# A change to a kernel

A Trainium2 kernel in raw Bass. Each change is traced through the code before it is run; then its result is given, and at the end why.

## The inputs

The reference program's inputs, by name, type and shape:

~~~text
L0_attn_input_states: float32 [2, 512, 512]
L0_attn_in_proj_w: float32 [18560, 512]
L0_attn_conv_w: float32 [10240, 1, 4]
L0_attn_conv_b: float32 [10240]
L0_attn_dt_bias: float32 [128]
L0_attn_A_log: float32 [128]
L0_attn_D: float32 [128]
L0_attn_norm_w: float32 [8192]
L0_attn_out_w: float32 [512, 8192]
L0_ffn_w1: float32 [1376, 512]
L0_ffn_w3: float32 [1376, 512]
L0_ffn_w2: float32 [512, 1376]
L0_ffn_lora_A1: float32 [16, 512]
L0_ffn_lora_B1: float32 [1376, 16]
L0_ffn_lora_A3: float32 [16, 512]
L0_ffn_lora_B3: float32 [1376, 16]
L0_ffn_lora_A2: float32 [16, 1376]
L0_ffn_lora_B2: float32 [512, 16]
~~~

## The kernel

This version passes the check below. Parts that the changes do not touch are left out, as marked.

~~~python
from contextlib import ExitStack
import concourse.bass as bass
from concourse import mybir
F32 = mybir.dt.float32
F32R = mybir.dt.float32r
ALU = mybir.AluOpType
ACT = mybir.ActivationFunctionType
P = 128
BATCH, SEQ, HID = 2, 512, 512
TOK = BATCH * SEQ
KT = HID // P
HEADS, HDIM, GROUPS = 128, 64, 8
GH = HEADS // GROUPS
GCH = GH * HDIM
CT = GCH // P
INTER = HEADS * HDIM
CHUNKS = TOK // P
SEQ_CHUNKS = SEQ // P
TILES = CT + 2
# ... lines 20 to 22 left out
FFN = 1376
FT = -(-FFN // P)
FLAST = FFN - (FT - 1) * P
RANK = 16
LORA_SCALE = 32.0 / 16.0
EPS = 1e-5
QUARTERS = 4
QH = GH // QUARTERS
RING = 2
PIECE = KT * P
GATE_PIECES = KT * GCH // PIECE
WPIECES = GATE_PIECES + CT
QV = 2
# ... lines 36 to 41 stand in the diff
LN_AT, ECUM_AT, TURN_COLS_AT, COLS_AT, FIRST_GAPS_AT = 1, (5, 7), (8, 10, 12, 14), (9, 11, 13, 15), 16
DT_AT, GAPS_TILE, SCORES_TILE = (1, 2), 7, 8
W_AT = [1 + w for w in range(GATE_PIECES)] + [1 + GATE_PIECES + w * 3 // 2 for w in range(CT)]
STACK = 3 * 2 * RANK
LA_COLS = KT * STACK + 2
NPAR = TILES * TAPS + TILES + CT
# ... lines 48 to 67 left out
def rows_of(m):
    return P if m < FT - 1 else FLAST
def build(nc, x_in, wx_in, w_in, wdt_in, par_in, dt_bias_in, a_log_in, d_in,
          w1_in, w3_in, w2_in, la_in, lb_in, l2_in, out):
    rows_dram = nc.dram_tensor("cum_scratch", (CHUNKS, HEADS, P), F32, kind="Internal").ap()
    cols_dram = nc.dram_tensor("cols_scratch", (GROUPS, P, 4 * CHUNKS * GH), F32, kind="Internal").ap()
    cdec_dram = nc.dram_tensor("cdec_scratch", (HEADS, CHUNKS), F32, kind="Internal").ap()
    with ExitStack() as ctx:
        def sb(name, shape, dt=F32):
            return ctx.enter_context(nc.sbuf_tensor(name, shape, dt))
        def sem(name):
            return ctx.enter_context(nc.semaphore(name))
        x_h, x_l = sb("x_h", [P, KT, TOK], F32R), sb("x_l", [P, KT, TOK], F32R)
# ... lines 81 to 84 left out
        raw = sb("raw", [P, 2 * RING, PIECE])
        raw_x, raw_w = raw[:, 0:RING, :], raw[:, RING:2 * RING, :]
        par = sb("par", [P, NPAR])
        acc = sb("acc", [P, CHUNKS, HID])
        ident = sb("ident", [P, P])
        causal = sb("causal", [P, P])
        minus_half = sb("minus_half", [P, 1])
        one = sb("one", [P, 1])
        cdecT = sb("cdecT", [P, CHUNKS])
        eps = sb("eps", [P, 1])
        stats = sb("stats", [P, CHUNKS, 6])
        moments = sb("moments", [P, CHUNKS, 2])
        inv_std = sb("inv_std", [P, CHUNKS])
# ... lines 98 to 100 left out
        x_ch = sb("x_ch", [P, CT, TOK])
# ... lines 102 to 106 left out
        decay = sb("decay", [P, GH, P])
        skip = sb("skip", [P, 2, GCH])
# ... lines 109 to 114 left out
        state = sb("state", [P, GCH])
# ... lines 116 to 121 stand in the diff
        w_raw = ([raw_w[:, n, :] for n in range(RING)] + [t[:, h * 512:(h + 1) * 512] for t in (xw, state) for h in range(2)]
                 + [skip[:, a, h * 512:(h + 1) * 512] for a in range(2) for h in range(2)]
# ... lines 124 to 130 stand in the diff
        sigz = y
        dtT, elastT, ecumT, ncumT = [x_ch[:, k, :] for k in range(4, 8)]
        colsT = [t[:, seq(b)] for t in (xw, state) for b in range(BATCH)]
        fw_h, fw_l = [w[:, :, :].rearrange("p k (a n) -> p (k a) n", a=2) for w in (wg_h, wg_l)]
        hid_h, hid_l = [w[:, :, :].rearrange("p (s a) n -> p s (a n)", a=2) for w in (ow_h, ow_l)]
        hidden = [x_ch[:, m, :] for m in range(CT)] + [skip[:, 0, :], skip[:, 1, :], y[:, :]]
# ... lines 137 to 141 left out
        lb_raw = lora[0:STACK, LA_COLS:LA_COLS + FFN]
        la_h, la_l = fw_h[:, FSPLIT - 1, 0:KT * STACK], fw_l[:, FSPLIT - 1, 0:KT * STACK]
        lb = [t[0:STACK, k, 0:rows_of(m)] for m, (t, k) in enumerate([(gT_h, k) for k in range(CT)]
                                                                      + [(gT_l, k) for k in range(FT - CT)])]
        low = [w[0:STACK, :, :].rearrange("p s n -> p (s n)") for w in (wx_h, wx_l)]
        a2 = [(skip[0:RANK, 1, :], y[0:RANK, :])[m // CT][:, (m % CT) * P:(m % CT) * P + rows_of(m)] for m in range(FT)]
        b2T = state[0:RANK, 512:1024]
# ... lines 149 to 164 stand in the diff
        cum0_loaded = sem("cum0_loaded")
        f_loaded = [sem(f"f_loaded{i}") for i in range(FRAW)]
        w2_loaded = [sem(f"w2_loaded{i}") for i in range(FT)]
# ... lines 168 to 170 left out
        const_ready = sem("const_ready")
# ... lines 172 to 178 stand in the diff
        x_h_ready = sem("x_h_ready")
        x_l_ready = sem("x_l_ready")
# ... lines 181 to 186 left out
        wx_l_ready = sem("wx_l_ready")
        w_h_ready = sem("w_h_ready")
        w_l_ready = sem("w_l_ready")
# ... lines 190 to 207 left out
        y_psum = sem("y_psum")
# ... lines 209 to 223 left out
        gT_l_ready = sem("gT_l_ready")
        o_psum = sem("o_psum")
        acc_ready = sem("acc_ready")
        la_h_ready = sem("la_h_ready")
        la_l_ready = sem("la_l_ready")
        lb_scaled = sem("lb_scaled")
        lb_h_ready = sem("lb_h_ready")
        lb_l_ready = sem("lb_l_ready")
        low_psum = sem("low_psum")
        low_h_ready = sem("low_h_ready")
        low_l_ready = sem("low_l_ready")
        b2_scaled = sem("b2_scaled")
        lora_psum = sem("lora_psum")
        merged = sem("merged")
        fw_h_ready = sem("fw_h_ready")
        fw_l_ready = sem("fw_l_ready")
# ... lines 240 to 243 left out
        hidden_ready = sem("hidden_ready")
# ... lines 245 to 253 left out
            return sum(1 for q in range(c) if q % SEQ_CHUNKS > 0)
# ... lines 255 to 262 stand in the diff
            return ap.rearrange("p (h d) -> p h d", h=ap.shape[1] // HDIM)
        def spread(ap, n):
            return ap.unsqueeze(2).broadcast_to([ap.shape[0], ap.shape[1], n])
# ... lines 266 to 274 left out
        def _(sp):
# ... lines 276 to 281 left out
            def load_cols(g):
                sp.dma_start(cols[:, :, :, :].rearrange("p k c h -> p (k c h)"), cols_dram[g]).then_inc(cols_loaded, 16)
                rows = cdec_dram.rearrange("(g h) c -> g (h c)", g=GROUPS)[g]
                sp.dma_start(cdec[:, :, :].rearrange("p h c -> p (h c)"),
                             rows.unsqueeze(0).broadcast_to([P, GH * CHUNKS])).then_inc(cols_loaded, 16)
                sp.dma_start(d_row[:, :], d_in[g].unsqueeze(0).broadcast_to([P, GH])).then_inc(cols_loaded, 16)
            def load_cum0(g):
                sp.dma_start(cum0[:, :], cols_dram[g, :, 0:GH]).then_inc(cum0_loaded, 16)
            def store_rows(b):
# ... lines 291 to 300 stand in the diff
                if c == 1:
# ... lines 302 to 315 left out
            def stream(g, t):
                if t + RING < TILES:
                    sp.wait_ge(wx_l_ready, g * TILES + t + 2)
                    load_wx(g, t + RING)
# ... lines 320 to 325 stand in the diff
                    for t in range(RING):
                        load_wx(following, t)
                    sp.wait_ge(w_l_ready, g * WPIECES + WPIECES)
                    for w in range(RING):
                        load_w(following, w)
# ... lines 331 to 342 stand in the diff
                    sp.wait_ge(g_ready, g * CHUNKS + CHUNKS)
                    for w in range(RING + 2, RING + 8):
                        load_w(following, w)
                    load_cols(following)
                    sp.wait_ge(sq_ready, g * CHUNKS + CHUNKS)
                    for w in range(RING + 8, RING + 10):
                        load_w(following, w)
                    sp.wait_ge(gT_psum, g * (2 * CHUNKS) + 2 * CHUNKS)
                    for w in range(RING + 10, WIDLE):
                        load_w(following, w)
            for t in range(TILES):
                stream(0, t)
                if t == 4:
# ... lines 356 to 359 left out
                    sp.dma_start(cdec_dram, cdecT[:, :]).then_inc(cdec_stored, 16)
# ... lines 361 to 367 stand in the diff
                        n = k * BATCH + b
                        sp.wait_ge(cols_out, n + 1)
                        dst = cols_dram.rearrange("g p (k b n) -> p g k b n", k=4, b=BATCH)[:, :, k, b, :]
                        sp.dma_start(dst, colsT[n % 4].rearrange("p (g n) -> p g n", g=GROUPS)).then_inc(cols_stored[n % 4], 16)
# ... lines 372 to 375 left out
            with sp.Fori(0, GROUPS - 1) as g:
                scan(g, g + 1)
                for t in range(TILES):
                    stream(g + 1, t)
# ... lines 380 to 393 stand in the diff
            sp.dma_start(b2T, l2_in[:, 0:HID]).then_inc(lora2_loaded, 16)
            sp.dma_start(skip[0:RANK, 1, :], l2_in[:, HID:HID + GCH]).then_inc(lora2_loaded, 16)
            sp.dma_start(y[0:RANK, 0:FFN - GCH], l2_in[:, HID + GCH:HID + FFN]).then_inc(lora2_loaded, 16)
            for m in range(FT):
                sp.dma_start(w2_raw[m][0:rows_of(m), :], w2_in[0:rows_of(m), m, :]).then_inc(w2_loaded[m], 16)
            for p in range(FRAW, 2 * FT):
                sp.wait_ge(fw_l_ready, p - FRAW + 1)
# ... lines 401 to 407 left out
        def _(pool):
# ... lines 409 to 411 left out
            pool.memset(minus_half[:, :], -0.5).then_inc(pool_step, 1)
            pool.memset(eps[:, :], EPS).then_inc(pool_step, 1)
            pool.wait_ge(pool_step, 5)
            pool.affine_select(out=ident[:, :], in_=ident[:, :], compare_op=ALU.not_equal, fill=1.0, base=0,
# ... lines 416 to 421 stand in the diff
                pool.tensor_tensor(wx_l[:, s, :], raw_x[:, s, :], wx_h[:, s, :].bitcast(F32),
                                   ALU.subtract).then_inc(wx_l_ready, 1)
            def w_low(g, w):
                pool.wait_ge(w_h_ready, g * WPIECES + w + 1)
                if w >= GATE_PIECES:
                    n = NORM0 + w - GATE_PIECES
                    pool.tensor_tensor(w_raw[w], w_raw[w], par[:, n:n + 1].broadcast_to([P, PIECE]),
                                       ALU.mult).then_inc(ow_scaled, 1)
                    pool.wait_ge(ow_scaled, g * CT + w - GATE_PIECES + 1)
                dst, src = w_part(w, wg_l, ow_l), w_part(w, wg_h, ow_h)
                pool.tensor_tensor(dst, w_raw[w], src.bitcast(F32), ALU.subtract).then_inc(w_l_ready, 1)
            def skip_of(g, c):
# ... lines 434 to 440 stand in the diff
                pool.wait_ge(par_loaded, g * 16 + 16)
                for n in range(HALVES):
                    if n % BATCH == 1 and n // BATCH + RING < TILES:
                        wx_low(g, n // BATCH + RING)
                    if n in W_AT:
                        w_low(g, W_AT.index(n))
            def scan(g, last):
                pool.wait_ge(cols_loaded, g * 48 + 48)
                skip_of(g, 0)
                for c in range(CHUNKS):
                    if c + 1 < CHUNKS:
                        skip_of(g, c + 1)
                    pool.wait_ge(sq_ready, g * CHUNKS + c + 1)
                    if c >= 2:
                        pool.wait_ge(acc_ready, g * CHUNKS + c - 1)
                    pool.tensor_tensor(mean_sq[:, c % 2:c % 2 + 1], ssq[:, c % 2:c % 2 + 1], eps[:, :],
                                       ALU.add).then_inc(mean_ready, 1)
# ... lines 458 to 463 stand in the diff
            with pool.Fori(0, GROUPS - 1) as g:
# ... lines 465 to 484 stand in the diff
                pool.tensor_tensor(fw_l[0:r, s, :], w2_raw[m][0:r, :], fw_h[0:r, s, :].bitcast(F32),
# ... lines 486 to 497 stand in the diff
                if t < 0:
                    act.wait_ge(wx_loaded[s], 16)
                elif s == wx_slot(-1):
                    act.wait_ge(wx_loaded[s], g * (16 * TILES // RING) + 16 * ((t + 1) // RING) + 16)
                else:
                    act.wait_ge(wx_loaded[s], g * (16 * TILES // RING) + 16 * (t // RING) + 16)
                if t >= RING:
                    act.wait_ge(proj_ready, g * HALVES + BATCH * (t - RING + 1))
                act.activation(wx_h[:, s, :], raw_x[:, s, :], ACT.Copy).then_inc(wx_h_ready, 1)
            def w_high(g, w):
                act.wait_ge(w_loaded[w], g * 16 + 16)
                if w < GATE_PIECES:
                    last = act.activation(w_part(w, wg_h, ow_h), w_raw[w], ACT.Copy)
                else:
# ... lines 512 to 521 stand in the diff
            wx_high(0, 0)
            act.wait_ge(small_loaded, 32)
            for b in range(BATCH):
                act.wait_ge(dt_psum, b + 1)
                act.activation(absz[:, seq(b)], dt_bank[b][:, :], ACT.Abs, bias=dt_bias[:, :]).then_inc(act_head, 1)
# ... lines 527 to 533 left out
            def head(n):
# ... lines 535 to 547 left out
                if n in COLS_AT:
# ... lines 549 to 551 left out
                    for b in range(BATCH):
# ... lines 553 to 556 left out
                        src = xt[b][:, :].rearrange("p (c g h) -> p g c h", c=SEQ_CHUNKS, g=GROUPS)
# ... lines 558 to 564 left out
            def tap_of(g, n):
# ... lines 566 to 569 left out
                act.activation(conv[:, n % 4, :], conv_bank[n % 4][:, :], ACT.Identity,
                               bias=par[:, CONV_B0 + t:CONV_B0 + t + 1],
# ... lines 572 to 577 left out
            def copy_x(g, c):
# ... lines 579 to 581 left out
                for h in range(2):
                    last = act.activation(skip[:, c % 2, half(h)], xt[h][:, :], ACT.Copy)
                last.then_inc(x_copied, 1)
            def copy_b(g, c):
                act.wait_ge(cb_psum, g * CHUNKS + c + 1)
# ... lines 587 to 596 stand in the diff
            def exp_of(g, c):
                for q in range(QUARTERS):
                    act.wait_ge(gap_act, (g * CHUNKS + c) * QUARTERS + q + 1)
                    act.wait_ge(gap_dve, (g * CHUNKS + c) * QUARTERS + q + 1)
                    d = decay[:, q * QH:(q + 1) * QH, :]
# ... lines 602 to 635 left out
            def scan(g, last):
                for c in range(CHUNKS):
                    if c + 1 < CHUNKS:
                        copy_x(g, c + 1)
                        copy_b(g, c + 1)
                    act.wait_ge(g_ready, g * CHUNKS + c + 1)
                    if c >= 2:
                        act.wait_ge(mean_ready, g * CHUNKS + c - 1)
                    act.activation(sg[:, :], y[:, :], ACT.Square, scale=GCH ** -0.5,
                                   accum_out=ssq[:, c % 2:c % 2 + 1]).then_inc(sq_ready, 1)
                    gT_high(g, c)
                    if not last and c >= CHUNKS - RING:
                        wx_high(g, TILES + c - CHUNKS + RING)
                    if c + 1 < CHUNKS or not last:
                        gaps_of(g, c + 1)
# ... lines 651 to 656 stand in the diff
                convolve(g + 1)
            scan(GROUPS - 1, True)
            act.wait_ge(lora_loaded, 32)
            act.wait_ge(gate_psum, GROUPS * CHUNKS)
            act.activation(la_h, la_raw, ACT.Copy).then_inc(la_h_ready, 1)
            act.activation(lb_raw, lb_raw, ACT.Copy, scale=LORA_SCALE).then_inc(lb_scaled, 1)
            def fw_high(p):
                n = KT * rows_of(p // 2)
                act.wait_ge(f_loaded[p % FRAW], 16 * (p // FRAW) + 16)
                if p == FSPLIT - 1:
                    act.wait_ge(low_psum, 2 * BATCH - 2)
                if p >= FSPLIT:
                    act.wait_ge(h_psum, (p - FSPLIT) // 2 * BATCH + BATCH)
                act.activation(fw_h[:, p % FSPLIT, 0:n], raw[:, p % FRAW, 0:n], ACT.Copy).then_inc(fw_h_ready, 1)
            def hid_high(m):
# ... lines 672 to 675 left out
                act.activation(hid_h[0:r, m % FHID, :], hidden[m][0:r, :], ACT.Copy).then_inc(hid_h_ready, 1)
            def w2_high(m):
                r, p = rows_of(m), 2 * FT + m
                if m < FSPLIT:
                    act.wait_ge(h_psum, (p - FSPLIT) // 2 * BATCH + BATCH)
                else:
# ... lines 682 to 706 stand in the diff
                    act.wait_ge(h_psum, n + 1)
                    if n >= 2:
                        act.wait_ge(hidden_ready, n - 1)
                    act.activation(silu1[0:r, b, :], proj[b][0:r, :], ACT.Silu).then_inc(h_silu, 1)
                if m + 2 < FT:
                    fw_high(2 * m + 4)
# ... lines 713 to 715 left out
                if m >= FT - 2:
                    w2_high(m - FT + 2)
            for m in range(FT):
                if m >= 2:
                    w2_high(m)
                if m >= FHID:
# ... lines 722 to 751 stand in the diff
                ins.then_inc(dve_head, 1)
# ... lines 753 to 789 left out
            def prepare_x(g, c):
                dve.wait_ge(xt_ready, g * CHUNKS + c + 1)
                for h in range(2):
                    last = dve.tensor_tensor(per_head(xdt[:, c % 2, half(h)]), per_head(xt[h][:, :]),
                                             spread(cols[:, DT, c, h * 8:h * 8 + 8], HDIM), ALU.mult)
                last.then_inc(xdt_ready, 1)
            def prepare_xw(g, c):
# ... lines 797 to 801 left out
                last = dve.tensor_tensor(per_head(xw[:, :]), per_head(xdt[:, c % 2, :]),
                                         spread(cols[:, ELAST, c, :], HDIM), ALU.mult)
                last.then_inc(xw_ready, 1)
            def prepare_cb(g, c):
# ... lines 806 to 815 stand in the diff
                    last.then_inc(gap_dve, 1)
            def prepare_scores(g, c):
                dve.wait_ge(cb_ready, g * CHUNKS + c + 1)
                for q in range(QUARTERS):
                    dve.wait_ge(exp_ready, (g * CHUNKS + c) * QUARTERS + q + 1)
                    d = decay[:, q * QH:(q + 1) * QH, :]
                    dve.tensor_tensor(d, d, cb[:, c % 2, :].unsqueeze(1).broadcast_to([P, QH, P]),
                                      ALU.mult).then_inc(score_ready, 1)
            def scale_across(g, c):
# ... lines 825 to 827 left out
                for h in range(2):
                    last = dve.tensor_tensor(per_head(proj[h][:, :]), per_head(proj[h][:, :]),
# ... lines 830 to 841 stand in the diff
                fade_state(g, c)
                dve.wait_ge(y_sum, g * CHUNKS + c + 1)
                if c % SEQ_CHUNKS > 0:
                    dve.wait_ge(z_ready, g * NINTER + n_inter(c) + 1)
                    for h in range(2):
                        last = dve.tensor_tensor(y[:, half(h)], y[:, half(h)], proj[h][:, :], ALU.add)
# ... lines 848 to 858 left out
            def advance_state(g, c):
# ... lines 860 to 865 left out
                for h in range(2):
                    if fade:
                        last = dve.tensor_tensor(state[:, half(h)], state[:, half(h)], xt[h][:, :], ALU.add)
# ... lines 869 to 882 left out
            def convolve(g, scores_tile, beside=None):
# ... lines 884 to 904 left out
                dve.wait_ge(w_l_ready, g * WPIECES + WPIECES)
# ... lines 906 to 908 left out
            def scan(g, last):
                for c in range(CHUNKS):
# ... lines 911 to 916 stand in the diff
                    if c + 1 < CHUNKS or not last:
                        prepare_gaps(g, c + 1)
                    if c + 1 < CHUNKS:
# ... lines 920 to 942 stand in the diff
                dve.wait_ge(w2_loaded[m], 16)
                w = w2_raw[m][0:r, :]
                dve.tensor_tensor(w, w, (cbb, ob)[m % 2][0:r, :], ALU.add).then_inc(merged, 1)
            def hid_low(m):
                r = rows_of(m)
# ... lines 948 to 961 left out
            for c in range(CHUNKS):
                dve.wait_ge(f_psum, c + 1)
                dve.tensor_tensor(acc[:, c, :], bank[c][:, :], acc[:, c, :], ALU.add).then_inc(result_ready, 1)
        @block.tensor
        def _(pe):
            def split_product(dst, terms, more=False):
                for k, (wh, wl, xh, xl) in enumerate(terms):
                    pe.matmul(dst, wh, xh, start=(k == 0), stop=False)
# ... lines 970 to 995 stand in the diff
                k = TURN_COLS_AT.index(n)
# ... lines 997 to 1035 left out
            def inside(g, c):
# ... lines 1037 to 1041 left out
                for h in range(GH):
                    if h % QH == 0:
# ... lines 1044 to 1050 stand in the diff
                pe.wait_ge(state_ready, g * NSTATE + n_state(c))
                pe.wait_ge(sg_ready, g * CHUNKS + c + 1)
                for h in range(2):
                    last = pe.matmul(proj[h][:, :], bcT[:, 1, tok(c)], state[:, half(h)], start=True, stop=True)
                last.then_inc(z_psum, 1)
            def new_state(g, c):
# ... lines 1057 to 1061 left out
                for h in range(2):
                    last = pe.matmul(xt[h][:, :], b_tok[:, c % 2, :], xw[:, half(h)], start=True, stop=True)
                last.then_inc(st_psum, 1)
            def turn_g(g, c):
                pe.wait_ge(g_ready, g * CHUNKS + c + 1)
                for h in range(2):
# ... lines 1068 to 1078 stand in the diff
            def project_in(g, n):
                t, b = n // BATCH, n % BATCH
                if b == 0:
                    pe.wait_ge(wx_l_ready, g * TILES + t + 2)
# ... lines 1083 to 1085 left out
            def convolve(g, first, beside=None):
# ... lines 1087 to 1090 left out
                    if beside:
                        beside(n)
# ... lines 1093 to 1099 stand in the diff
                    if c + 1 < CHUNKS:
                        turn_x(g, c + 1)
                        match(g, c + 1)
                    if c > 0:
                        inside(g, c)
                        across(g, c)
                    if c == 0:
# ... lines 1107 to 1171 stand in the diff
    import numpy as np
# ... lines 1173 to 1204 left out
    lb = np.concatenate([a["ffn_lora_B1"].T, a["ffn_lora_B3"].T] * 3, axis=0)
# ... lines 1206 to 1229 left out
~~~

## The check

Each version is built for the chip and then run in the instruction-level simulator with its race detector on. The run must end, and the outputs must be finite and agree with the reference within bounds. A version can fail by a data race, a semaphore race, a deadlock, NaN or inf, wrong values, a read of memory that it has not written, or a refusal by the build. The simulator fills memory that was never written with NaN and refuses most reads of bytes that still belong to an earlier tile. The race detector takes semaphore waits and drains, with what follows from them, as order. Queue order serves between TensorE's matmuls and transposes, except in the row-tile case below; on another engine it does not order a compute instruction's write after an earlier compute instruction's read, whatever the distance. It also counts as data races, when nothing orders them, two engines on one PSUM bank and 32-partition quadrant, reads included; two matmuls from different row tiles of one tiling mode into one bank and quadrant; and two Pool instructions in which different Q7 cores both read or both write the same 16 partitions, the cores being counted from each operand's start partition. A wait on an engine's compute instruction covers its earlier compute instructions. Most reads of SBUF or PSUM bytes last written under another tensor's name are refused, padding included.

## Change 1, to the kernel above

~~~diff
--- before.py
+++ after.py
@@ -36,6 +36,7 @@
 FRAW = 4
 FSPLIT = 8
 FHID = 4
+FLATE = 3
 CB_AT, COPY_AT, SCORES_AT = 8, 11, 13
 SILU_LAG = 3
 EARLY = 2
@@ -116,6 +117,8 @@
         ssq = sb("ssq", [P, 2])
         mean_sq = sb("mean_sq", [P, 2])
         rstd = sb("rstd", [P, 2])
+        def tok(c):
+            return slice(c * P, (c + 1) * P)
         def seq(b):
             return slice(b * SEQ, (b + 1) * SEQ)
         conv = xdt[:, :, :].rearrange("p a (b n) -> p (a b) n", b=2)
@@ -124,7 +127,10 @@
                  + [t[:, h * 512:(h + 1) * 512] for t in (sg, y) for h in range(2)])
         WIDLE = len(w_raw)
         w_raw = w_raw + [raw_w[:, n, :] for n in range(WPIECES - WIDLE)]
-        xn = skip[:, 0, :].rearrange("p (a n) -> p a n", a=2)
+        def xn(k, c):
+            if k == 0:
+                return skip[:, 0, (c % 2) * HID:(c % 2 + 1) * HID].rearrange("p (k t) -> p k t", k=KT)
+            return x_ch[:, 0:KT, tok(c)]
         absz = lnp = decay[:, 0:8, :].rearrange("p h t -> p (h t)")
         expz = fix = decay[:, 8:16, :].rearrange("p h t -> p (h t)")
         onep = dA = sg
@@ -149,16 +155,17 @@
         bank = [ctx.enter_context(nc.psum_tensor(f"bank{i}", [P, 512], F32)) for i in range(8)]
         proj, xt, yb, cbb, ob = bank[0:2], bank[2:4], bank[4:6], bank[6], bank[7]
         conv_bank = proj + yb
-        ln_bank = xt + yb
         dt_bank = (cbb, ob)
-        low_bank = proj
+        low_bank = yb
+        def norm_bank(k, c):
+            return (xt + yb)[c % 4] if k == 0 else ob if c < CHUNKS - 2 else (cbb, yb[1])[c - CHUNKS + 2]
         x_loaded = [sem(f"x_loaded{i}") for i in range(CHUNKS)]
         small_loaded = sem("small_loaded")
         wx_loaded = [sem(f"wx_loaded{i}") for i in range(RING)]
         w_loaded = [sem(f"w_loaded{i}") for i in range(WPIECES)]
         par_loaded = sem("par_loaded")
         cols_loaded = sem("cols_loaded")
-        decay_loaded = sem("decay_loaded")
+        decay_loaded = [sem(f"decay_loaded{q}") for q in range(QUARTERS)]
         rows_stored = sem("rows_stored")
         cdec_stored = sem("cdec_stored")
         cols_stored = [sem(f"cols_stored{i}") for i in range(2 * BATCH)]
@@ -172,7 +179,7 @@
         pool_step = sem("pool_step")
         stats_ready = sem("stats_ready")
         moments_ready = sem("moments_ready")
-        std_ready = sem("std_ready")
+        var_ready = sem("var_ready")
         inv_ready = sem("inv_ready")
         xn_ready = sem("xn_ready")
         xnT_psum = sem("xnT_psum")
@@ -255,8 +262,6 @@
         def n_fade(c):
             return sum(1 for q in range(c) if 0 < q % SEQ_CHUNKS < SEQ_CHUNKS - 1)
         NSTATE, NINTER, NFADE = n_state(CHUNKS), n_inter(CHUNKS), n_fade(CHUNKS)
-        def tok(c):
-            return slice(c * P, (c + 1) * P)
         def half(h):
             return slice(h * 512, (h + 1) * 512)
         def per_head(ap):
@@ -291,10 +296,10 @@
                 cs = slice(b * SEQ_CHUNKS, (b + 1) * SEQ_CHUNKS)
                 sp.dma_start(rows_dram[cs].rearrange("c h t -> h c t"),
                              ncumT[:, seq(b)].rearrange("p (c t) -> p c t", c=SEQ_CHUNKS)).then_inc(rows_stored, 16)
-            def load_decay(g, c):
-                rows = rows_dram[c].rearrange("(g h) t -> g (h t)", g=GROUPS)[g]
-                sp.dma_start(decay[:, :, :].rearrange("p h t -> p (h t)"),
-                             rows.unsqueeze(0).broadcast_to([P, GH * P])).then_inc(decay_loaded, 16)
+            def load_decay(g, c, q):
+                rows = rows_dram[c].rearrange("(n h) t -> n (h t)", h=QH)[g * QUARTERS + q]
+                sp.dma_start(decay[:, q * QH:(q + 1) * QH, :].rearrange("p h t -> p (h t)"),
+                             rows.unsqueeze(0).broadcast_to([P, QH * P])).then_inc(decay_loaded[q], 16)
             x_t = x_in.rearrange("(c p) n -> c p n", p=P)
             for c in range(CHUNKS):
                 sp.dma_start(acc[:, c, :], x_t[c]).then_inc(x_loaded[c], 16)
@@ -320,6 +325,10 @@
                 if WIDLE + t < WPIECES:
                     sp.wait_ge(w_l_ready, g * WPIECES + t + 1)
                     load_w(g, WIDLE + t)
+            def load_f(p):
+                n = KT * rows_of(p // 2)
+                src = (w1_in, w3_in)[p % 2][:, (p // 2) * PIECE:(p // 2) * PIECE + n]
+                sp.dma_start(raw[:, p % FRAW, 0:n], src).then_inc(f_loaded[p % FRAW], 16)
             def scan(g, following):
                 if following is not None:
                     sp.wait_ge(wx_l_ready, g * TILES + TILES + 1)
@@ -331,12 +340,18 @@
                     sp.wait_ge(x_ready, g * HALVES + HALVES)
                     load_cum0(following)
                     load_par(following)
+                else:
+                    sp.wait_ge(wx_l_ready, GROUPS * TILES + 1)
+                    sp.wait_ge(w_l_ready, GROUPS * WPIECES)
+                    for p in range(FRAW):
+                        load_f(p)
                 for c in range(CHUNKS):
-                    sp.wait_ge(y_psum, g * CHUNKS + c + 1)
-                    if c + 1 < CHUNKS:
-                        load_decay(g, c + 1)
-                    elif following is not None:
-                        load_decay(following, 0)
+                    for q in range(QUARTERS):
+                        sp.wait_ge(y_psum, (g * CHUNKS + c) * QUARTERS + q + 1)
+                        if c + 1 < CHUNKS:
+                            load_decay(g, c + 1, q)
+                        elif following is not None:
+                            load_decay(following, 0, q)
                 if following is not None:
                     for w in range(RING, RING + 2):
                         load_w(following, w)
@@ -361,7 +376,8 @@
                     for w in range(RING + 8, WIDLE):
                         load_w(0, w)
                     sp.wait_ge(rows_stored, 16 * BATCH)
-                    load_decay(0, 0)
+                    for q in range(QUARTERS):
+                        load_decay(0, 0, q)
                 if t >= TILES - 4:
                     k = t - TILES + 4
                     for b in range(BATCH):
@@ -380,14 +396,6 @@
             scan(GROUPS - 1, None)
             sp.dma_start(lora[:, 0:LA_COLS], la_in).then_inc(lora_loaded, 16)
             sp.dma_start(lb_raw, lb_in).then_inc(lora_loaded, 16)
-            def load_f(p):
-                n = KT * rows_of(p // 2)
-                src = (w1_in, w3_in)[p % 2][:, (p // 2) * PIECE:(p // 2) * PIECE + n]
-                sp.dma_start(raw[:, p % FRAW, 0:n], src).then_inc(f_loaded[p % FRAW], 16)
-            sp.wait_ge(wx_l_ready, GROUPS * TILES + 1)
-            sp.wait_ge(w_l_ready, GROUPS * WPIECES)
-            for p in range(FRAW):
-                load_f(p)
             sp.wait_ge(g_ready, GROUPS * CHUNKS)
             sp.wait_ge(sq_ready, GROUPS * CHUNKS)
             sp.wait_ge(gT_psum, GROUPS * CHUNKS * 2)
@@ -416,6 +424,12 @@
                                pattern=[[-1, P]], channel_multiplier=1).then_inc(const_ready, 1)
             pool.affine_select(out=causal[:, :], in_=causal[:, :], compare_op=ALU.is_ge, fill=0.0, base=0,
                                pattern=[[1, P]], channel_multiplier=-1).then_inc(const_ready, 1)
+            def norm_inverse(k, c):
+                n = k * CHUNKS + c
+                pool.wait_ge(moments_ready, n + 1)
+                pool.tensor_tensor(inv_std[:, c:c + 1], moments[:, c, 1:2], eps[:, :], ALU.add).then_inc(var_ready, 1)
+                pool.wait_ge(var_ready, n + 1)
+                pool.tensor_tensor(inv_std[:, c:c + 1], inv_std[:, c:c + 1], minus_half[:, :], ALU.pow).then_inc(inv_ready, 1)
             def wx_low(g, t):
                 pool.wait_ge(wx_h_ready, g * TILES + t + 2)
                 s = wx_slot(t)
@@ -434,7 +448,10 @@
                 pool.wait_ge(x_copied, g * CHUNKS + c + 1)
                 s = per_head(skip[:, c % 2, :])
                 pool.tensor_tensor(s, s, spread(d_row[:, :], HDIM), ALU.mult).then_inc(skip_ready, 1)
-            wx_low(0, -1)
+            for c in range(CHUNKS):
+                norm_inverse(0, c)
+                if c == 5:
+                    wx_low(0, -1)
             wx_low(0, 0)
             wx_low(0, 1)
             def weights(g):
@@ -458,6 +475,8 @@
                     pool.wait_ge(mean_ready, g * CHUNKS + c + 1)
                     pool.tensor_tensor(rstd[:, c % 2:c % 2 + 1], mean_sq[:, c % 2:c % 2 + 1], minus_half[:, :],
                                        ALU.pow).then_inc(rstd_ready, 1)
+                    if last and c > 0:
+                        norm_inverse(1, c - 1)
                     if not last and c >= CHUNKS - RING:
                         wx_low(g, TILES + c - CHUNKS + RING)
             weights(0)
@@ -465,20 +484,25 @@
                 scan(g, False)
                 weights(g + 1)
             scan(GROUPS - 1, True)
+            norm_inverse(1, CHUNKS - 1)
             pool.wait_ge(la_h_ready, 1)
             pool.tensor_tensor(la_l, la_raw, la_h.bitcast(F32), ALU.subtract).then_inc(la_l_ready, 1)
-            pool.wait_ge(la_l_ready, 1)
+            def fw_low(p):
+                n = KT * rows_of(p // 2)
+                pool.wait_ge(fw_h_ready, p + 1)
+                pool.tensor_tensor(fw_l[:, p % FSPLIT, 0:n], raw[:, p % FRAW, 0:n], fw_h[:, p % FSPLIT, 0:n].bitcast(F32),
+                                   ALU.subtract).then_inc(fw_l_ready, 1)
+            for p in range(FRAW):
+                fw_low(p)
+            pool.wait_ge(fw_l_ready, FRAW)
             pool.wait_ge(lb_h_ready, FT)
             for m in range(FT):
                 mid = slice(2 * RANK, 4 * RANK)
                 pool.tensor_tensor(lb[m][mid, :], lb_raw[mid, m * P:m * P + rows_of(m)], lb[m][mid, :].bitcast(F32),
                                    ALU.subtract).then_inc(lb_l_ready, 1)
             pool.wait_ge(lb_l_ready, FT)
-            for p in range(2 * FT):
-                n = KT * rows_of(p // 2)
-                pool.wait_ge(fw_h_ready, p + 1)
-                pool.tensor_tensor(fw_l[:, p % FSPLIT, 0:n], raw[:, p % FRAW, 0:n], fw_h[:, p % FSPLIT, 0:n].bitcast(F32),
-                                   ALU.subtract).then_inc(fw_l_ready, 1)
+            for p in range(FRAW, 2 * FT):
+                fw_low(p)
             for m in range(FT):
                 r, s = rows_of(m), (2 * FT + m) % FSPLIT
                 pool.wait_ge(w2_h_ready, m + 1)
@@ -486,12 +510,9 @@
                                    ALU.subtract).then_inc(w2_l_ready, 1)
         @block.scalar
         def _(act):
-            def norm_root(k, c):
-                act.wait_ge(moments_ready, k * CHUNKS + c + 1)
-                act.activation(inv_std[:, c:c + 1], moments[:, c, 1:2], ACT.Sqrt, bias=EPS).then_inc(std_ready, 1)
             def norm_high(k, c):
                 act.wait_ge(xnT_psum, k * CHUNKS + c + 1)
-                act.activation(x_h[:, :, tok(c)], ln_bank[c % 4][:, :].rearrange("p (k t) -> p k t", k=KT),
+                act.activation(x_h[:, :, tok(c)], norm_bank(k, c)[:, :].rearrange("p (k t) -> p k t", k=KT),
                                ACT.Copy).then_inc(x_h_ready, 1)
             def wx_high(g, t):
                 s = wx_slot(t)
@@ -512,10 +533,7 @@
                     n = NORM0 + w - GATE_PIECES
                     last = act.activation(w_part(w, wg_h, ow_h), w_raw[w], ACT.Copy, scale=par[:, n:n + 1])
                 last.then_inc(w_h_ready, 1)
-            norm_root(0, 0)
             for c in range(CHUNKS):
-                if c + 1 < CHUNKS:
-                    norm_root(0, c + 1)
                 norm_high(0, c)
                 if c == 1:
                     wx_high(0, -1)
@@ -587,10 +605,10 @@
                 act.wait_ge(cb_ready, g * CHUNKS + c + 1)
                 act.activation(b_tok[:, c % 2, :], cbb[:, P:2 * P], ACT.Copy).then_inc(b_tok_ready, 1)
             def gaps_of(g, c):
-                act.wait_ge(decay_loaded, g * (16 * CHUNKS) + 16 * c + 16)
                 if c == CHUNKS:
                     act.wait_ge(cum0_loaded, g * 16 + 16)
                 for q in range(QUARTERS):
+                    act.wait_ge(decay_loaded[q], g * (16 * CHUNKS) + 16 * c + 16)
                     for h in range(q * QH + QV, (q + 1) * QH):
                         last = act.activation(decay[:, h, :], decay[:, h, :], ACT.Relu, bias=cum_col(c, h))
                     last.then_inc(gap_act, 1)
@@ -651,6 +669,8 @@
                         exp_of(g, c + 1)
                     if c + 1 < CHUNKS:
                         gate_of(g, c + 1)
+                    if last and c > 0:
+                        norm_high(1, c - 1)
             convolve(0, head)
             with act.Fori(0, GROUPS - 1) as g:
                 scan(g, False)
@@ -682,25 +702,22 @@
                     act.wait_ge(f_step, m - FSPLIT + 1)
                 act.wait_ge(merged, m + 1)
                 act.activation(fw_h[0:r, p % FSPLIT, :], w2_raw[m][0:r, :], ACT.Copy).then_inc(w2_h_ready, 1)
-            norm_root(1, 0)
-            for c in range(CHUNKS):
-                if c + 1 < CHUNKS:
-                    norm_root(1, c + 1)
-                norm_high(1, c)
-                if c < FRAW:
-                    fw_high(c)
-                if c == FRAW:
-                    act.wait_ge(o_psum, GROUPS * CHUNKS)
-                    act.wait_ge(lb_scaled, 1)
-                    for m in range(FT):
-                        act.activation(lb[m], lb_raw[:, m * P:m * P + rows_of(m)], ACT.Copy).then_inc(lb_h_ready, 1)
-            for b in range(BATCH):
+            for p in range(FRAW):
+                fw_high(p)
+            act.wait_ge(o_psum, GROUPS * CHUNKS)
+            act.wait_ge(lb_scaled, 1)
+            for m in range(FT):
+                act.activation(lb[m], lb_raw[:, m * P:m * P + rows_of(m)], ACT.Copy).then_inc(lb_h_ready, 1)
+            def low_high(b):
                 act.wait_ge(low_psum, b + 1)
                 for k in range(2):
                     act.activation(low[k][:, seq(b)], low_bank[b][0:STACK, :], ACT.Copy,
                                    scale=masks[0:STACK, k:k + 1]).then_inc(low_h_ready, 1)
+            low_high(0)
+            norm_high(1, CHUNKS - 1)
             act.wait_ge(lora2_loaded, 48)
             act.activation(b2T, b2T, ACT.Copy, scale=LORA_SCALE).then_inc(b2_scaled, 1)
+            low_high(1)
             for m in range(FT):
                 for b in range(BATCH):
                     n, r = m * BATCH + b, rows_of(m)
@@ -722,30 +739,33 @@
                     hid_high(m)
         @block.vector
         def _(dve):
-            def norm(k):
-                for i in range(CHUNKS + 3):
-                    if i < CHUNKS:
-                        c = i
-                        if k == 0:
-                            dve.wait_ge(x_loaded[c], 16)
-                        dve.bn_stats(stats[:, c, :], acc[:, c, :]).then_inc(stats_ready, 1)
-                        dve.wait_ge(stats_ready, k * CHUNKS + c + 1)
-                        dve.bn_aggr(moments[:, c, :], stats[:, c, :]).then_inc(moments_ready, 1)
-                    if i >= 3:
-                        c = i - 3
-                        dve.wait_ge(x_h_ready, k * CHUNKS + c + 1)
-                        dve.tensor_tensor(x_l[:, :, tok(c)], ln_bank[c % 4][:, :].rearrange("p (k t) -> p k t", k=KT),
-                                          x_h[:, :, tok(c)].bitcast(F32), ALU.subtract).then_inc(x_l_ready, 1)
-                    if 1 <= i <= CHUNKS:
-                        c = i - 1
-                        dve.wait_ge(std_ready, k * CHUNKS + c + 1)
-                        dve.reciprocal(inv_std[:, c:c + 1], inv_std[:, c:c + 1]).then_inc(inv_ready, 1)
-                        dve.wait_ge(inv_ready, k * CHUNKS + c + 1)
-                        if c >= 2:
-                            dve.wait_ge(xnT_psum, k * CHUNKS + c - 1)
-                        dve.tensor_scalar(xn[:, c % 2, :], acc[:, c, :], moments[:, c, 0:1], inv_std[:, c:c + 1],
-                                          ALU.subtract, ALU.mult).then_inc(xn_ready, 1)
-            norm(0)
+            def norm_moments(k, c):
+                n = k * CHUNKS + c
+                if k == 0:
+                    dve.wait_ge(x_loaded[c], 16)
+                else:
+                    dve.wait_ge(acc_ready, (GROUPS - 1) * CHUNKS + c + 1)
+                dve.bn_stats(stats[:, c, :], acc[:, c, :]).then_inc(stats_ready, 1)
+                dve.wait_ge(stats_ready, n + 1)
+                dve.bn_aggr(moments[:, c, :], stats[:, c, :]).then_inc(moments_ready, 1)
+            def norm_apply(k, c):
+                n = k * CHUNKS + c
+                dve.wait_ge(inv_ready, n + 1)
+                if k == 0 and c >= 2:
+                    dve.wait_ge(xnT_psum, c - 1)
+                dve.tensor_scalar(xn(k, c), acc[:, c, :].rearrange("p (k t) -> p k t", k=KT), moments[:, c, 0:1],
+                                  inv_std[:, c:c + 1], ALU.subtract, ALU.mult).then_inc(xn_ready, 1)
+            def norm_low(k, c):
+                dve.wait_ge(x_h_ready, k * CHUNKS + c + 1)
+                dve.tensor_tensor(x_l[:, :, tok(c)], norm_bank(k, c)[:, :].rearrange("p (k t) -> p k t", k=KT),
+                                  x_h[:, :, tok(c)].bitcast(F32), ALU.subtract).then_inc(x_l_ready, 1)
+            for i in range(CHUNKS + 3):
+                if i < CHUNKS:
+                    norm_moments(0, i)
+                if i >= 3:
+                    norm_low(0, i - 3)
+                if 1 <= i <= CHUNKS:
+                    norm_apply(0, i - 1)
             done = [0]
             def step(ins):
                 done[0] += 1
@@ -806,10 +826,10 @@
                 dve.wait_ge(cb_psum, g * CHUNKS + c + 1)
                 dve.tensor_tensor(cb[:, c % 2, :], cbb[:, 0:P], causal[:, :], ALU.mult).then_inc(cb_ready, 1)
             def prepare_gaps(g, c):
-                dve.wait_ge(decay_loaded, g * (16 * CHUNKS) + 16 * c + 16)
                 if c == CHUNKS:
                     dve.wait_ge(cum0_loaded, g * 16 + 16)
                 for q in range(QUARTERS):
+                    dve.wait_ge(decay_loaded[q], g * (16 * CHUNKS) + 16 * c + 16)
                     for h in range(q * QH, q * QH + QV):
                         last = dve.tensor_scalar(decay[:, h, :], decay[:, h, :], cum_col(c, h), 0.0,
                                                  ALU.add, ALU.max)
@@ -830,12 +850,12 @@
                                              spread(cols[:, ECUM, c, h * 8:h * 8 + 8], HDIM), ALU.mult)
                 last.then_inc(z_ready, 1)
             def combine(g, c):
-                dve.wait_ge(y_psum, g * CHUNKS + c + 1)
                 dve.wait_ge(skip_ready, g * CHUNKS + c + 1)
                 if c > 0:
                     dve.wait_ge(sq_ready, g * CHUNKS + c)
                     dve.wait_ge(gT_psum, (g * CHUNKS + c) * 2)
                 for h in range(2):
+                    dve.wait_ge(y_psum, (g * CHUNKS + c) * QUARTERS + (h + 1) * (QUARTERS // 2))
                     last = dve.tensor_tensor(y[:, half(h)], yb[h][:, :], skip[:, c % 2, half(h)], ALU.add)
                 last.then_inc(y_sum, 1)
                 scale_across(g, c)
@@ -911,6 +931,8 @@
                     if c + 1 < CHUNKS:
                         prepare_x(g, c + 1)
                         prepare_cb(g, c + 1)
+                    if last and c > 1:
+                        norm_low(1, c - 2)
                     combine(g, c)
                     advance_state(g, c)
                     gT_low(g, c)
@@ -920,23 +942,31 @@
                         prepare_xw(g, c + 1)
                     if c > 0:
                         accumulate(g, c - 1)
+                        if last:
+                            norm_moments(1, c - 1)
                     if c + 1 < CHUNKS:
                         prepare_scores(g, c + 1)
+                    if last and c > 0:
+                        norm_apply(1, c - 1)
                 accumulate(g, CHUNKS - 1)
             convolve(0, SCORES_TILE, head)
             with dve.Fori(0, GROUPS - 1) as g:
                 scan(g, False)
                 convolve(g + 1, SCORES_AT // BATCH)
             scan(GROUPS - 1, True)
-            dve.wait_ge(acc_ready, GROUPS * CHUNKS)
-            norm(1)
-            bot = slice(4 * RANK, STACK)
-            for b in range(BATCH):
+            def low_low(b):
+                bot = slice(4 * RANK, STACK)
                 dve.wait_ge(low_h_ready, b * 2 + 2)
                 for k in range(2):
                     dve.scalar_tensor_tensor(out=low[k][bot, seq(b)], in0=low_bank[b][bot, :], scalar=masks[bot, k:k + 1],
                                              in1=low[k][bot, seq(b)].bitcast(F32), op0=ALU.mult,
                                              op1=ALU.subtract).then_inc(low_l_ready, 1)
+            norm_moments(1, CHUNKS - 1)
+            norm_low(1, CHUNKS - 2)
+            norm_apply(1, CHUNKS - 1)
+            low_low(0)
+            norm_low(1, CHUNKS - 1)
+            low_low(1)
             def merge(m):
                 r = rows_of(m)
                 dve.wait_ge(lora_psum, m + 1)
@@ -970,26 +1000,26 @@
                     pe.matmul(dst, wh, xl, start=False, stop=False)
                     last = pe.matmul(dst, wl, xh, start=False, stop=(k == len(terms) - 1 and not more))
                 return last
-            def norm_transpose(k, chunks):
-                for c in chunks:
-                    pe.wait_ge(xn_ready, k * CHUNKS + c + 1)
-                    if c >= 4:
-                        pe.wait_ge(x_l_ready, k * CHUNKS + c - 3)
-                    for q in range(KT):
-                        last = pe.transpose(ln_bank[c % 4][:, tok(q)], xn[:, c % 2, tok(q)], ident[:, :])
-                    last.then_inc(xnT_psum, 1)
+            def norm_transpose(k, c):
+                pe.wait_ge(xn_ready, k * CHUNKS + c + 1)
+                if k == 0 and c >= 4:
+                    pe.wait_ge(x_l_ready, c - 3)
+                for q in range(KT):
+                    last = pe.transpose(norm_bank(k, c)[:, tok(q)], xn(k, c)[:, q, :], ident[:, :])
+                last.then_inc(xnT_psum, 1)
             def wx_product(dst, t, b):
                 s = wx_slot(t)
                 return split_product(dst, [(wx_h[:, s, tok(q)], wx_l[:, s, tok(q)], x_h[:, q, seq(b)], x_l[:, q, seq(b)])
                                            for q in range(KT)])
             pe.wait_ge(const_ready, 2)
-            norm_transpose(0, range(CHUNKS - 1))
+            for c in range(CHUNKS - 1):
+                norm_transpose(0, c)
             pe.wait_ge(wx_l_ready, 1)
             for b in range(BATCH):
                 pe.wait_ge(x_l_ready, SEQ_CHUNKS * (b + 1))
                 wx_product(dt_bank[b][:, :], -1, b).then_inc(dt_psum, 1)
                 if b == 0:
-                    norm_transpose(0, range(CHUNKS - 1, CHUNKS))
+                    norm_transpose(0, CHUNKS - 1)
             def turn_cols(n):
                 if n not in TURN_COLS_AT:
                     return
@@ -1044,7 +1074,8 @@
                         pe.wait_ge(score_ready, (g * CHUNKS + c) * QUARTERS + h // QH + 1)
                     last = pe.matmul(yb[h // 8][:, (h % 8) * HDIM:(h % 8 + 1) * HDIM], decay[:, h, :],
                                      xdt[:, c % 2, h * HDIM:(h + 1) * HDIM], start=True, stop=True)
-                last.then_inc(y_psum, 1)
+                    if h % QH == QH - 1:
+                        last.then_inc(y_psum, 1)
             def across(g, c):
                 if c % SEQ_CHUNKS == 0:
                     return
@@ -1068,11 +1099,13 @@
                     for k in range(4):
                         last = pe.transpose(yb[h][:, tok(k)], y[:, tok(h * 4 + k)], ident[:, :])
                     last.then_inc(gT_psum, 1)
-            def project_out(g, c):
+            def project_out(g, c, last=False):
                 if c == 0:
                     pe.wait_ge(w_l_ready, g * WPIECES + WPIECES)
                 else:
                     pe.wait_ge(acc_ready, g * CHUNKS + c)
+                    if last and c > 1:
+                        pe.wait_ge(x_l_ready, CHUNKS + min(c, CHUNKS - 2) - 1)
                 pe.wait_ge(gT_l_ready, (g * CHUNKS + c) * 2 + 2)
                 split_product(ob[:, :], [(gT_h[:, k, :], gT_l[:, k, :], ow_h[:, k, :], ow_l[:, k, :])
                                          for k in range(CT)]).then_inc(o_psum, 1)
@@ -1093,7 +1126,7 @@
                 gate(g, 0, (0,))
                 turn_x(g, 0)
                 gate(g, 0, (1,))
-            def scan(g):
+            def scan(g, last):
                 for c in range(CHUNKS):
                     if c == 0:
                         inside(g, c)
@@ -1107,65 +1140,78 @@
                         gate(g, 1, (0,))
                     new_state(g, c)
                     if c > 0:
-                        project_out(g, c - 1)
+                        project_out(g, c - 1, last)
                     turn_g(g, c)
                     if c + 1 < CHUNKS:
                         gate(g, c + 1, (0, 1) if c > 0 else (1,))
+                    if last and c > 0:
+                        norm_transpose(1, c - 1)
             convolve(0, 0, turn_cols)
             with pe.Fori(0, GROUPS - 1) as g:
-                scan(g)
+                scan(g, False)
                 for n in range(EARLY):
                     project_in(g + 1, n)
                 project_out(g, CHUNKS - 1)
                 convolve(g + 1, EARLY)
-            scan(GROUPS - 1)
-            project_out(GROUPS - 1, CHUNKS - 1)
-            pe.wait_ge(acc_ready, GROUPS * CHUNKS)
-            norm_transpose(1, range(CHUNKS))
-            pe.wait_ge(la_l_ready, 1)
-            for b in range(BATCH):
+            scan(GROUPS - 1, True)
+            project_out(GROUPS - 1, CHUNKS - 1, True)
+            def low_product(b):
                 pe.wait_ge(x_l_ready, CHUNKS + SEQ_CHUNKS * (b + 1))
                 split_product(low_bank[b][0:STACK, :], [
                     (la_h[:, q * STACK:(q + 1) * STACK], la_l[:, q * STACK:(q + 1) * STACK], x_h[:, q, seq(b)], x_l[:, q, seq(b)])
                     for q in range(KT)]).then_inc(low_psum, 1)
+            def second_lora(m):
+                if m >= 2:
+                    pe.wait_ge(merged, m - 1)
+                pe.matmul((cbb, ob)[m % 2][0:rows_of(m), :], a2[m], b2T, start=True, stop=True).then_inc(lora_psum, 1)
+            pe.wait_ge(la_l_ready, 1)
+            low_product(0)
             for m in range(FT):
                 r = rows_of(m)
-                pe.wait_ge(b2_scaled, 1)
                 if m >= 2:
-                    pe.wait_ge(merged, m - 1)
-                pe.matmul((cbb, ob)[m % 2][0:r, :], a2[m], b2T, start=True, stop=True).then_inc(lora_psum, 1)
+                    second_lora(m)
                 pe.wait_ge(fw_l_ready, 2 * m + 2)
                 for b in range(BATCH):
                     if m > 0:
                         pe.wait_ge(hidden_ready, (m - 1) * BATCH + b + 1)
-                    else:
-                        pe.wait_ge(lb_l_ready, FT)
-                        pe.wait_ge(low_l_ready, b * 2 + 2)
+                    elif b > 0:
+                        norm_transpose(1, CHUNKS - 1)
+                        pe.wait_ge(b2_scaled, 1)
+                        pe.wait_ge(acc_ready, GROUPS * CHUNKS)
+                        pe.wait_ge(x_l_ready, 2 * CHUNKS - 1)
+                        second_lora(0)
+                        second_lora(1)
+                        low_product(b)
                     for k, (dst, p) in enumerate(((proj[b], 2 * m), (xt[b], 2 * m + 1))):
                         s = p % FSPLIT
                         split_product(dst[0:r, :], [
                             (fw_h[:, s, q * r:(q + 1) * r], fw_l[:, s, q * r:(q + 1) * r], x_h[:, q, seq(b)], x_l[:, q, seq(b)])
                             for q in range(KT)], more=True)
+                        if m == 0:
+                            pe.wait_ge(lb_l_ready, FT)
+                            pe.wait_ge(low_l_ready, b * 2 + 2)
                         last = pe.matmul(dst[0:r, :], lb[m], low[k][:, seq(b)], start=False, stop=True)
                     last.then_inc(h_psum, 1)
-            pe.wait_ge(hidden_ready, FT * BATCH)
-            pe.wait_ge(merged, FT)
             def second(m, c):
                 r, s = rows_of(m), (2 * FT + m) % FSPLIT
                 a, b = hid_h[0:r, m % FHID, tok(c)], hid_l[0:r, m % FHID, tok(c)]
                 pe.matmul(bank[c][:, :], a, fw_h[0:r, s, :], start=(m == 0), stop=False)
                 pe.matmul(bank[c][:, :], a, fw_l[0:r, s, :], start=False, stop=False)
                 return pe.matmul(bank[c][:, :], b, fw_h[0:r, s, :], start=False, stop=(m == FT - 1))
-            for m in range(FT - FHID):
+            for m in range(FT - FLATE):
                 pe.wait_ge(hid_l_ready, m + 1)
                 pe.wait_ge(w2_l_ready, m + 1)
-                for c in range(CHUNKS):
+                for c in (4, 5, 6, 7, 0, 2, 1, 3):
+                    if m == 0 and c == 6:
+                        pe.wait_ge(merged, FT)
+                    if m == 0 and c in (0, 1):
+                        pe.wait_ge(hidden_ready, FT * BATCH - 1 + c)
                     last = second(m, c)
                 last.then_inc(f_step, 1)
             pe.wait_ge(hid_l_ready, FT)
             pe.wait_ge(w2_l_ready, FT)
             for c in range(CHUNKS):
-                for m in range(FT - FHID, FT):
+                for m in range(FT - FLATE, FT):
                     last = second(m, c)
                 last.then_inc(f_psum, 1)
 def kernel(**inputs):
~~~

### Trace

1. Hunks in order.
 - FLATE=3; `tok` moved up.
 - `xn(k, c)`: halves of skip[:,0] for k=0, x_ch[:,0:4,tok(c)] for k=1.
 - `low_bank = yb`; `norm_bank`: xt+yb for k=0; for k=1 `ob` for c<6, cbb for c=6, yb[1] for c=7.
 - decay_loaded becomes four semaphores; std_ready becomes var_ready.
 - SP: load_decay per quarter, load_f moved to the start of the last scan.
 - Pool: norm_inverse (add, pow), fw_low split.
 - ACT: norm_root removed, norm_high(1, c-1) inside the last scan, low_high.
 - DVE: norm split into moments, apply and low, interleaved with the last scan.
 - PE: y_psum per quarter, norm_transpose(1, c-1) in the last scan, an extra wait in project_out, second_lora, a new order in the tail.

2. Decay quarters. PE increments y_psum at heads 3, 7, 11, 15, so four per chunk. SP waits `(g*CHUNKS+c)*QUARTERS+q+1` and reloads quarter q, which PE has then finished reading. Row index g*4+q with QH=4 selects heads 16g+4q onward. Each quarter's semaphore gains 16 per chunk; both readers wait 16c+16 past g*128. combine waits 4c+2 for yb[0] (heads 0-7) and 4c+4 for yb[1]. PE writing yb[1] while DVE reads yb[0] uses different banks. These hold.

3. load_f early. Are the raw slots free? wx_l_ready counts 1+8*10=81 in all, and the wait is GROUPS*TILES+1=81; `w_l_ready` waits for its total too. Pool's subtraction is the last reader of each raw piece and follows ACT's copy through wx_h_ready and w_h_ready, so all four slots are free.

4. Norm for k=0. moments_ready leads to Pool's add, then var_ready, then pow, then inv_ready, then DVE's apply. minus_half is written under pool_step before the affine_selects, whose start waits for 5. The xn half is reused after xnT_psum c-1. Pool's pow on fp32 [P,1] is the form that rstd already uses. norm_transpose for c>=4 still waits x_l_ready c-3. Nothing is left open here.

5. xn for k=1 in x_ch. Is x_ch[:, 0:4, tok(c-1)] still needed when norm_apply(1, c-1) writes it during scan c? The x transposes of chunk c-1 ended before `xt_ready` for that chunk, which prepare_x awaited on DVE. Later, `hidden[m]` overwrites x_ch: b=0 touches columns 0-511, and its h_psum follows the transposes of chunks 0-6 on PE; chunk 7 is transposed before the b=1 increment. Closed by PE order and h_psum.

6. x_h overwritten in the last scan: gate(c+1) precedes norm_transpose(1, c-1) on PE, and norm_high waits xnT_psum, so the gate of chunk c-1 has read its columns.

7. Bank ob in the last scan. It now serves project_out and the norm transposes in turn. PE in scan c runs: inside(c), across(c), new_state(c), project_out(c-1), turn_g(c), gate, norm_transpose(1, c-1). DVE in scan c runs: prepare_x(c+1), prepare_cb(c+1), norm_low(1, c-2), combine, advance_state, gT_low(c), prepare_xw, accumulate(c-1), norm_moments, prepare_scores, norm_apply(1, c-1). The transpose of chunk c-1 into ob comes after accumulate(c-1), since xn_ready is later on DVE. That direction holds.

8. The other direction: what stops project_out in scan c+1 from overwriting ob before norm_low(1, c-1) has read the transpose? The lines are `if last and c > 1: pe.wait_ge(x_l_ready, CHUNKS + min(c, CHUNKS - 2) - 1)`. norm_low(1, j) brings x_l_ready to 8+j+1.
 - Scan 1 ends with transpose chunk 0 into ob. Scan 2 runs project_out(1): c=1, so the new wait is skipped. norm_low(1, 0) is in DVE scan 2. The needed wait would be 9.
 - Scan 3: project_out(2) waits 8+2-1=9, which is norm_low(1, 0). ob holds chunk 1, whose norm_low(1, 1) gives 10.
 - Scan 7: project_out(6) waits 8+6-1=13, norm_low(1, 4). ob holds chunk 5, whose read gives 14.
 The count is one short at every trip.

9. Does another wait supply the order? In project_out(c), `acc_ready, g*CHUNKS+c` covers accumulate(c-1), in DVE scan c; `gT_l_ready` covers gT_low(c), also DVE scan c. norm_low(1, c-1) is in DVE scan c+1, after both. Earlier on PE in scan c+1: inside waits on score_ready, made by prepare_scores in DVE scan c; across waits on state_ready for the state advanced earlier and on sg_ready, whose producer is not printed, though the DVE scan body contains no such step. new_state's waits are left out; the bytes it takes (xw, xt) are released on DVE by prepare_xw in scan c and by prepare_x(c+2), which precedes norm_low. The first PE wait plainly past norm_low is g_ready in turn_g, after project_out. No printed line orders them.

10. ACT's norm_high(1, c-1), at the end of ACT scan c, may be covered by a later ACT copy that PE awaits; DVE's read is not. PE writes and DVE reads the same ob bank on all quadrants. The Trainium skill's PSUM page says that such a pairing is not arbitrated by the chip and must be guarded with a semaphore by bank and quadrant.

11. Tail, briefly. ACT: low_high(0), norm_high(1,7), b2_scaled, low_high(1). PE: low_product(0), the b=0 products, norm_transpose(1,7), the b2_scaled wait, second_lora, low_product(1). DVE: low_low(0), norm_low(1,7), low_low(1). Every awaited item is earlier in that chain, so no cycle shows. cbb is guarded by x_l_ready 15, ob by acc_ready 64, yb[1] by x_l_ready 16. In the second product, banks 0 and 2 wait hidden_ready 21, banks 1 and 3 wait 22, and 6 and 7 wait merged. f_step reaches 8, while the largest hid wait needs 7.

12. Weighing: space, operand rules and the tail show no fault. The off-by-one guard on ob leaves DVE's norm_low(1, 0) unordered with PE's project_out(1) in the last scan, and likewise for later chunks. The values may come out right if DVE is quick, but the detector goes by semaphores. A data race on PSUM is expected, first in scan 2 of the last group; the residual doubt is in new_state's unprinted waits.

Verdict before the run: it fails with a data race (chance of passing: 9 in 100).

### Result

The version failed with a data race.

~~~text
PsumBankConflict: PSUM bank conflict (core 0): PE WRITE(bank7) and the earlier DVE READ(bank7) both use PSUM bank 7, partitions 0-31, and nothing orders them: the earlier instruction is DVE instruction #2115 and engine PE is only synchronized with DVE instructions through #2113.
Prior Instruction I-4186 : DVE TensorTensor wait:S[x_h_ready]>=9 out=[dt.float32r@x_l_set:[[4096, 128], [1024, 4], [1, 128]]] in=[dt.float32@bank7_set:[[512, 128], [1, 512]], dt.float32@x_h_set:[[4096, 128], [1024, 4], [1, 128]]] op=AluOpType.subtract  update:S[x_l_ready]++1
Current Instruction I-6620 :  PE Matmult wait:S[gT_l_ready]>=116 out=[dt.float32@bank7_set:[[512, 128], [1, 512]]] in=[dt.float32r@ow_h_set:[[4096, 128], [1, 512]], dt.float32r@gT_h_set:[[1024, 128], [1, 128]]] start_tensor_calc=True stop_tensor_calc=False tile_size=(128, 128) tile_position=(0, 0) 
~~~

## Trying a fix

Step 8 found it: `x_h_ready>=9` is DVE's norm_low(1, 0) reading bank7 (`ob`); `gT_l_ready>=116` is PE's project_out(7, 1). DVE #2115 lies past #2113. project_out(c) needs x_l_ready at 8+c, from c=1; chunk 5 caps it at 14.

~~~diff
--- before.py
+++ after.py
@@ -1105,6 +1105,6 @@
                 else:
                     pe.wait_ge(acc_ready, g * CHUNKS + c)
-                    if last and c > 1:
-                        pe.wait_ge(x_l_ready, CHUNKS + min(c, CHUNKS - 2) - 1)
+                    if last:
+                        pe.wait_ge(x_l_ready, CHUNKS + min(c, CHUNKS - 2))
                 pe.wait_ge(gT_l_ready, (g * CHUNKS + c) * 2 + 2)
                 split_product(ob[:, :], [(gT_h[:, k, :], gT_l[:, k, :], ow_h[:, k, :], ow_l[:, k, :])
~~~

Each project_out(c) from c=1 now waits for norm_low(1, c-1), which itself follows ACT's read of `ob`. That read precedes combine in DVE scan c+1 and needs only earlier PE work, so no cycle appears. The cap of 14 matters: 15 would wait for norm_low(1, 6), behind accumulate(7), and deadlock. The residual risk is a later fault in the tail or in left-out waits that this race hid; the printed guards there look sufficient. Chance of passing: 85 in 100.

The patched version passed the check.

The run confirms that the raised guard ends the reported race and brings no deadlock in the simulator; the patched version was not run on a chip. The patch cures the fault: for c from 1 to 6, the awaited count of `x_l_ready` is reached only when `norm_low(1, c-1)`, the last reader of the transposed chunk in `ob`, is done, and the change keeps its interleaving. It gives up only the overlap that was unsafe. The forecast's "Each project_out(c) from c=1 now waits for norm_low(1, c-1)" fails at c=7, which waits for 14, that is `norm_low(1, 5)`. Its deadlock at 15 rests on the left-out body of `accumulate`.

## Why change 1 failed

The rule that decides the case is on the Trainium skill's PSUM page: PE and DVE accesses to one bank and quadrant need a semaphore between them. A chip could suffer a collision or an overwritten transpose (not run).

Before the change, the second norm began after `acc_ready` had reached `GROUPS * CHUNKS` and used `xt + yb`, so it never shared `ob` with `project_out`.

The trace in hindsight. The verdict was right, and step 8 decided it: the skipped wait at c=1, with 9 needed, is exactly the reported pair. Step 9 left `new_state`'s waits, which are not printed, as a doubt; the message settles it for that pair, since PE's order stops short of the read. Its remark that `g_ready` is the first wait past `norm_low` rests on unprinted lines, as does step 11's "largest hid wait needs 7". Step 10's cover for ACT's read also stays unseen; the repaired wait covers that read too, because `norm_low` waits on `x_h_ready`. The passing run agrees with the tail check in step 11 for the simulator.

To carry over. When a change makes two uses of one PSUM bank alternate inside a loop, work out for each trip which increment the last reader of the bank on each other engine makes, and check that some wait before the next write covers it, directly or through a later step, the first trip included.
